# A change to a kernel

A Trainium2 kernel in raw Bass. Each change is traced through the code before it is run; then its result is given, and at the end why.

## The inputs

From the reference program:

~~~python
kernel_name = 'mk_pixart_seq_d1_seqx_r4_4d4d7d'
~~~

The reference program's inputs, by name, type and shape:

~~~text
x: float32 [4, 1024, 256]
cond_1024: float32 [4, 256]
ctx_768: float32 [4, 77, 192]
L0_xcond_ln1_w: float32 [256]
L0_xcond_ln1_b: float32 [256]
L0_xcond_g1_w: float32 [256, 256]
L0_xcond_g1_b: float32 [256]
L0_xcond_b1_w: float32 [256, 256]
L0_xcond_b1_b: float32 [256]
L0_xcond_ln2_w: float32 [256]
L0_xcond_ln2_b: float32 [256]
L0_xcond_g2_w: float32 [256, 256]
L0_xcond_g2_b: float32 [256]
L0_xcond_b2_w: float32 [256, 256]
L0_xcond_b2_b: float32 [256]
L0_xcond_sa_wq: float32 [256, 1024]
L0_xcond_sa_wkv: float32 [256, 2048]
L0_xcond_sa_wo: float32 [1024, 256]
L0_xcond_sa_bo: float32 [256]
L0_xcond_ca_lnc_w: float32 [192]
L0_xcond_ca_lnc_b: float32 [192]
L0_xcond_ca_wq: float32 [256, 1024]
L0_xcond_ca_wkv: float32 [192, 2048]
L0_xcond_ca_wo: float32 [1024, 256]
L0_xcond_ca_bo: float32 [256]
L0_xcond_ff_w1: float32 [256, 1024]
L0_xcond_ff_b1: float32 [1024]
L0_xcond_ff_w2: float32 [1024, 256]
L0_xcond_ff_b2: float32 [256]
~~~

## The kernel

This version passes the check below. Parts that the changes do not touch are left out, as marked.

~~~python
from contextlib import ExitStack
import numpy as np
import concourse.bass as bass
from concourse import mybir
F32 = mybir.dt.float32
F16 = mybir.dt.float16
ALU = mybir.AluOpType
ACT = mybir.ActivationFunctionType
AX_X = mybir.AxisListType.X
P = 128
B, N, D = 4, 1024, 256
M, DC = 77, 192
H, DH = 16, 64
MID = H * DH
HID = 4 * D
PAIRS = H // 2
TT = N // P
KD = D // P
KM = MID // P
HALF = N // 2
DH2 = 2 * DH
EPS = 1e-5
WS = 64.0
MS = 64.0
def clear_semaphores(nc, sems):
    nc.all_engine_barrier()
    nc.clear_and_free_semaphores(sems)
    nc.all_engine_barrier()
def prepare(nc, tag, consts, x_src, cond, norm, weights, xT_hi, xT_lo, context=None):
    lnw, lnb, gw, gb, bw, bb = norm
    with ExitStack() as ctx:
        def sb(name, shape, dt=F32):
            return ctx.enter_context(nc.sbuf_tensor(f"{tag}_{name}", shape, dt))
        sems = []
        ctx.callback(clear_semaphores, nc, sems)
        def sem(name):
            sems.append(nc.alloc_semaphore(f"{tag}_{name}"))
            return sems[-1]
# ... lines 39 to 56 left out
        ps_gate = ctx.enter_context(nc.psum_tensor(f"{tag}_gate", [P, 2, KD, B], F32))
        ps_t = [ctx.enter_context(nc.psum_tensor(f"{tag}_t{i}", [P, HALF], F32)) for i in range(4)]
# ... lines 59 to 61 left out
        s_x = [sem(f"s_x{b}") for b in range(B)]
# ... lines 63 to 73 left out
        VARIANCE, STEPS = 3, 8
        first_w = [0, 0] + [len(weights) * n // (B - 1) for n in range(1, B)]
        if context is not None:
# ... lines 77 to 84 left out
            ps_c = [ctx.enter_context(nc.psum_tensor(f"{tag}_c{k}", [P, HALF], F32)) for k in range(2)]
# ... lines 86 to 88 left out
        def _(sp):
            x_v = x_src.rearrange("b (t p) d -> b p t d", p=P)
            sp.dma_start(xs[:, 0], x_v[0]).then_inc(s_x[0], 16)
            sp.dma_start(ident[:], consts["identity"]).then_inc(s_ident, 16)
            for k in range(KD):
# ... lines 94 to 100 left out
            for b in range(1, B):
                sp.dma_start(xs[:, b], x_v[b]).then_inc(s_x[b], 16)
            if context is not None:
                sp.dma_start(cs[:], c_src.rearrange("b m d -> m b d")).then_inc(s_c, 16)
# ... lines 105 to 112 left out
        def _(pool):
            for b in range(B):
                for n in range(4):
                    k, h = n // 2, n % 2
                    pool.wait_ge(s_hi, 4 * b + n + 1)
                    pool.tensor_tensor(xT_lo[:, b, k, h * HALF:(h + 1) * HALF], xn[:, n, :],
                                       xT_hi[:, b, k, h * HALF:(h + 1) * HALF], ALU.subtract).then_inc(s_lo, 1)
        @block.scalar
        def _(act):
            def deviations(i):
                rows, tiles = (P, TT) if i < B else (M, B)
                at = (slice(0, rows), i, slice(0, tiles))
                act.wait_ge(s_stat, STEPS * i + VARIANCE)
                act.activation(root[at], var[at], ACT.Sqrt).then_inc(s_root, 1)
            def normalise(b):
                act.wait_ge(s_stat, STEPS * (b + 1))
                for t in range(TT):
                    ins = act.activation(xs[:, b, t, :], xs[:, b, t, :], ACT.Identity, bias=shift[:, b, t:t + 1],
                                         scale=rstd[:, b, t:t + 1])
                ins.then_inc(s_xc, 1)
# ... lines 133 to 183 left out
        def _(dve):
            def variances(i, source, tiles, rows):
                for t in range(tiles):
                    ins = dve.bn_stats(stats[0:rows, i, t, :], source[:, t, :])
                ins.then_inc(s_stat, 1)
                dve.wait_ge(s_stat, STEPS * i + 1)
                for t in range(tiles):
                    ins = dve.bn_aggr(mv[0:rows, i, t, :], stats[0:rows, i, t, :])
                ins.then_inc(s_stat, 1)
                dve.wait_ge(s_stat, STEPS * i + 2)
                dve.tensor_scalar(var[0:rows, i, 0:tiles], mv[0:rows, i, 0:tiles, 1], EPS, None,
                                  ALU.add).then_inc(s_stat, 1)
# ... lines 196 to 215 left out
                def wide(i, n):
                    return cols[:, i:i + n, :].rearrange("p i (k a) -> p (i k) a", a=1).broadcast_to([P, n * KD, B])
# ... lines 218 to 227 left out
            def context_norm():
                dve.wait_ge(s_c, 48)
                variances(B, cs, B, M)
                reciprocals(B, B, M)
                dve.wait_ge(s_stat, STEPS * (B + 1))
                for b in range(B):
                    ins = dve.tensor_scalar(cs[:, b, :], cs[:, b, :], mv[0:M, B, b, 0:1], rstd[0:M, B, b:b + 1],
                                            ALU.subtract, ALU.mult)
                ins.then_inc(s_cn, 1)
                for i, op in enumerate((ALU.mult, ALU.add)):
                    dve.wait_ge(s_cn, i + 1)
                    dve.tensor_tensor(cs[:], cs[:], crow[:, i:i + 1, :].broadcast_to([M, B, DC]), op).then_inc(s_cn, 1)
            def weights_low(b):
                for n in range(first_w[b], first_w[b + 1]):
                    src, w_hi, w_lo = weights[n]
                    rows = min(P, src.shape[0])
                    dve.wait_ge(s_whi, n + 1)
                    dve.scalar_tensor_tensor(out=w_lo[0:rows], in0=staged[0:rows, n, :], scalar=WS,
                                             in1=w_hi[0:rows], op0=ALU.mult, op1=ALU.subtract).then_inc(s_wlo, 1)
# ... lines 247 to 253 left out
            for b in range(2):
                dve.wait_ge(s_x[b], 16)
                variances(b, xs[:, b], TT, P)
                reciprocals(b, TT, P)
            tables()
            for b in range(B):
                if b + 2 < B:
                    dve.wait_ge(s_x[b + 2], 16)
                    variances(b + 2, xs[:, b + 2], TT, P)
                for n in range(4):
# ... lines 264 to 280 left out
def pair_at(j):
    if isinstance(j, int):
        return j // PAIRS % B, bass.ds(j % PAIRS * P, P)
    return (j >> 3) & (B - 1), bass.ds((j & (PAIRS - 1)) * P, P)
def split_product(pe, out, k_tiles, lhs, rhs, lhs_at, rhs_at, start=True, stop=True):
    terms = [(k, a, b) for k in k_tiles for a, b in ((0, 0), (1, 0), (0, 1))]
    for i, (k, a, b) in enumerate(terms):
        ins = pe.matmul(out, lhs[a][lhs_at(k)], rhs[b][rhs_at(k)], start=(start and i == 0),
                        stop=(stop and i == len(terms) - 1))
    return ins
def output_projection(pe, o_hi, o_lo, wo, ps_y, s_y, s_yr, b, s_ot, parts):
    o, last = (o_hi, o_lo), KM - 1
    def product(t, ks, start, stop):
        ts = slice(t * P, (t + 1) * P)
        return split_product(pe, ps_y[t % 4], ks, o, wo, lambda k: (slice(None), k, ts),
                             lambda k: (slice(None), k, slice(None)), start, stop)
# ... lines 297 to 301 left out
            pe.wait_ge(s_ot, 1 + parts * (KM * b + last) + 1)
        product(t, (last,), False, True).then_inc(s_y, 1)
    pe.wait_ge(s_ot, 1 + parts * KM * (b + 1))
    for t in range(4, TT):
        pe.wait_ge(s_yr, 1 + TT * b + t - 3)
        product(t, range(KM), True, True).then_inc(s_y, 1)
def self_attention(nc, consts, x_src, x_dst, bo, xT, wq, wk, wv, wo):
    NK = N // P
    MAXB = 4 * TT
    STEP_MAX = {1: range(0, 6), 2: range(6, 11), 3: range(11, 16), 4: range(16, 22), 5: range(22, 27),
                6: range(27, 32)}
    ident16, ropeC, ropeS, ones32 = consts["ident16"], consts["ropeC"], consts["ropeS"], consts["ones32"]
    with ExitStack() as ctx:
        def sb(name, shape, dt=F32):
            return ctx.enter_context(nc.sbuf_tensor(f"sa_{name}", shape, dt))
        def ps(name, shape):
            return ctx.enter_context(nc.psum_tensor(f"sa_{name}", shape, F32))
        def sem(name):
            return ctx.enter_context(nc.semaphore(f"sa_{name}"))
        q_hh = sb("q_hh", [P, 2, 2, N], F16)
# ... lines 322 to 327 left out
        lo = sb("lo", [P, 2, N], F16)
        v_pair = sb("v_pair", [P, 2, NK, P])
        probs = sb("probs", [P, 2, 2, N])
        acc = sb("acc", [P, 2, N])
# ... lines 332 to 335 left out
        xr = sb("xr", [P, TT, D])
# ... lines 337 to 346 left out
        s_x = sem("s_x")
        s_xb = sem("s_xb")
        s_swap = [sem("s_swapk"), sem("s_swapq")]
        s_stack = [sem("s_stackk"), sem("s_stackq")]
# ... lines 351 to 356 left out
        s_kq_r = sem("s_kq_r")
# ... lines 358 to 379 left out
        s_out = sem("s_out")
        block = ctx.enter_context(nc.Block())
        x_v = x_src.rearrange("b (t p) d -> b p t d", p=P)
        y_v = x_dst.rearrange("b (t p) d -> b p t d", p=P)
        @block.sync
        def _(sp):
            def swap(j):
                for i in range(2):
                    sp.wait_ge(s_kq_r, 4 * j + 2 * i + 2)
                    sp.dma_start(swp[0:P:2, i, :], raw[1:P:2, i, :]).then_inc(s_swap[i], 16)
                    sp.dma_start(swp[1:P:2, i, :], raw[0:P:2, i, :]).then_inc(s_swap[i], 16)
            def stack(j, par):
                for i in range(2):
                    sp.wait_ge(s_hi, 2 * j + i + 1)
                    for x in range(2):
                        mine = hi[DH * x:DH * x + DH, i, :]
                        first, second = ((k_hl[0:DH], k_h1[0:DH]), (q_hh[0:DH], q_hh[DH:P]))[i]
                        sp.dma_start(first[:, par, x, :], mine).then_inc(s_stack[i], 16)
                        sp.dma_start(second[:, par, x, :], mine).then_inc(s_stack[i], 16)
                    sp.wait_ge(s_lo, 2 * j + i + 1)
                    for x in range(2):
                        dst = (k_hl[DH:P], q_lm[0:DH])[i]
                        sp.dma_start(dst[:, par, x, :], lo[DH * x:DH * x + DH, i, :]).then_inc(s_stack[i], 16)
            sp.dma_start(bo_row[:, 0, :], bo.partition_broadcast(P)).then_inc(s_bo, 16)
            swap(0)
            sp.wait_ge(s_init, 4)
            stack(0, 0)
            swap(1)
            for b in range(B):
                if b >= 1:
                    sp.wait_ge(s_out, 16 * b)
                sp.dma_start(xr[:], x_v[b]).then_inc(s_x, 16)
                with sp.Fori(0, PAIRS // 2) as pp:
                    for par in range(2):
                        g = b * PAIRS + pp * 2 + par
                        sp.wait_ge(s_st, 1 + 2 * NK * g)
                        stack(g + 1, 1 - par)
                        swap(g + 2)
                sp.wait_ge(s_yr, 1 + TT * b + TT)
                sp.dma_start(y_v[b], xr[:]).then_inc(s_out, 16)
            sp.wait_ge(s_out, 16 * B)
            for i in range(2):
                sp.wait_ge(s_swap[i], 32 * (B * PAIRS + 2))
                sp.wait_ge(s_stack[i], 96 * (B * PAIRS + 1))
        @block.gpsimd
        def _(pool):
            def rotate(j, i, table):
                pool.wait_ge(s_swap[i], 32 * j + 32)
                if table == 0:
                    pool.tensor_tensor(raw[:, i, :], raw[:, i, :], ropeC[:, :], ALU.mult).then_inc(s_cos, 1)
                else:
                    pool.tensor_tensor(swp[:, i, :], swp[:, i, :], ropeS[:, :], ALU.mult).then_inc(s_sin, 1)
            def low(j, i):
                pool.wait_ge(s_hi, 2 * j + i + 1)
                pool.wait_ge(s_stack[i], 96 * j)
                pool.tensor_tensor(lo[:, i, :], raw[:, i, :], hi[:, i, :], ALU.subtract).then_inc(s_lo, 1)
            def add_probs(g, kt):
                pool.wait_ge(s_p, 1 + 2 * NK * g + 2 * kt + 1)
                if kt == 1:
                    before = probs[:, 0, 0, :]
                else:
                    before = acc[:, 0, :]
                    pool.wait_ge(s_acc0, (NK - 1) * g + kt - 1)
                pool.tensor_tensor(acc[:, 0, :], before, probs[:, kt % 2, 0, :], ALU.add).then_inc(s_acc0, 1)
            for i in range(2):
                rotate(1, i, 0)
                rotate(1, i, 1)
            for i in range(2):
                low(1, i)
            pool.wait_ge(s_bo, 16)
            with pool.Fori(0, B) as b:
                with pool.Fori(0, PAIRS) as p:
                    g = b * PAIRS + p
                    for kt in range(1, NK):
                        add_probs(g, kt)
                        if kt <= 4:
                            rotate(g + 2, (kt - 1) // 2, (kt - 1) % 2)
                        elif kt <= 6:
                            low(g + 2, kt - 5)
                pool.wait_ge(s_x, 16 * b + 16)
                pool.tensor_tensor(xr[:], xr[:], bo_row[:].broadcast_to([P, TT, D]), ALU.add).then_inc(s_xb, 1)
        @block.tensor
        def _(pe):
            def project(j, first):
                b, cols = pair_at(j)
                for i, w in enumerate((wk, wq)):
                    for c in range(2):
                        if i == 0:
                            for s, v in first(c):
                                pe.wait_ge(s, v)
                        else:
                            pe.wait_ge(s_kq_r, 4 * j + c + 1)
                        split_product(pe, ps_turn[c][:, :], range(KD), w, xT, lambda k: (slice(None), k, cols),
                                      lambda k, c=c: (slice(None), b, k, slice(c * HALF, (c + 1) * HALF)))\
                            .then_inc(s_kq_w, 1)
            def project_v(j):
                b, cols = pair_at(j)
                for c in range(2):
                    for q in range(4):
                        ks = slice((4 * c + q) * P, (4 * c + q + 1) * P)
                        ins = split_product(pe, ps_turn[c][:, q * P:(q + 1) * P], range(KD), xT, wv,
                                            lambda k, ks=ks: (slice(None), b, k, ks),
                                            lambda k: (slice(None), k, cols))
                    ins.then_inc(s_v_w, 1)
            def max_block(j, par, n):
                if n >= 2:
                    pe.wait_ge(s_max_r, MAXB * j + n - 1)
                x, t, c = n // (2 * TT), n // 2 % TT, n % 2
                pe.matmul(ps_turn[c][:, :], q_hh[:, par, x, t * P:(t + 1) * P],
                          k_hl[:, par, x, c * HALF:(c + 1) * HALF], start=True, stop=True).then_inc(s_max_w, 1)
            def max_rows(j, x):
                pe.wait_ge(s_z, 2 * j + x + 1)
                for c in range(2):
                    if x == 0:
                        pe.wait_ge(s_max_r, MAXB * (j + 1) - 1 + c)
                    else:
                        pe.wait_ge(s_row_r, 4 * j + c + 1)
                    for q in range(4):
                        ins = pe.matmul(ps_turn[c][0:DH + 1, q * P:(q + 1) * P], zcol[:, x, 4 * c + q, :],
                                        ident16[:, :], start=True, stop=True)
                    ins.then_inc(s_row_w, 1)
            def scores(par, x, kt, c):
                cs, ks = slice(c * HALF, (c + 1) * HALF), slice(kt * P, (kt + 1) * P)
                pe.matmul(ps_s[x][:, cs], k_hl[:, par, x, ks], q_hh[:, par, x, cs], start=True, stop=False)
                return pe.matmul(ps_s[x][:, cs], k_h1[:, par, x, ks], q_lm[:, par, x, cs], start=False, stop=True)
            def values(par, kt, c):
                cs = slice(c * HALF, (c + 1) * HALF)
                for x in range(2):
                    ins = pe.matmul(ps_o[DH * x:DH * x + DH, cs], v_pair[:, par, kt, DH * x:DH * x + DH],
                                    probs[:, kt % 2, x, cs], start=(kt == 0), stop=(kt == NK - 1))
                return ins
            project(0, lambda c: ())
            for c in range(2):
                pe.wait_ge(s_kq_r, 3 + c)
            project_v(0)
            project(1, lambda c: ((s_v_r, c + 1),))
            for i in range(2):
                pe.wait_ge(s_stack[i], 96)
            pe.wait_ge(s_kq_r, 8)
            for n in range(MAXB):
                max_block(0, 0, n)
            max_rows(0, 0)
            max_rows(0, 1)
            pe.sem_inc(s_st, 1)
            with pe.Fori(0, B) as b:
                with pe.Fori(0, PAIRS // 2) as pp:
                    for par in range(2):
                        g = b * PAIRS + pp * 2 + par
                        pe.wait_ge(s_yr, 1 + TT * b)
                        pe.wait_ge(s_row_r, 4 * (g + 1))
                        for kt in range(NK):
                            blocks = STEP_MAX.get(kt, ())
                            if kt == 1:
                                for i in range(2):
                                    pe.wait_ge(s_stack[i], 96 * (g + 2))
                                pe.wait_ge(s_kq_r, 4 * (g + 3))
                            for x in range(2):
                                if kt == 0:
                                    pe.wait_ge(s_p, 1 + 2 * NK * g)
                                else:
                                    pe.wait_ge(s_p, 1 + 2 * NK * g + 2 * (kt - 1) + x + 1)
                                for c in range(2):
                                    ins = scores(par, x, kt, c)
                                    if c == 1:
                                        ins.then_inc(s_st, 1)
                                    if 2 * x + c < len(blocks):
                                        max_block(g + 1, 1 - par, blocks[2 * x + c])
                            if kt == 0:
                                pe.wait_ge(s_sum_r, 1 + 2 * g)
                                project_v(g + 1)
                                project(g + 2, lambda c: ((s_v_r, 2 * (g + 1) + c + 1),))
                            else:
                                pe.wait_ge(s_p, 1 + 2 * NK * g + 2 * kt)
                                if kt == 1:
                                    pe.wait_ge(s_oev, 1 + g)
                                    pe.wait_ge(s_v_r, 2 * (g + 1))
                                for c in range(2):
                                    ins = values(par, kt - 1, c)
                                    if c == 1:
                                        ins.then_inc(s_pv, 1)
                                    if 4 + c < len(blocks):
                                        max_block(g + 1, 1 - par, blocks[4 + c])
                            if kt == 6:
                                max_rows(g + 1, 0)
                        max_rows(g + 1, 1)
                        pe.wait_ge(s_p, 1 + 2 * NK * (g + 1))
                        for c in range(2):
                            ins = values(par, NK - 1, c)
                        ins.then_inc(s_pv, 1)
                        pe.wait_ge(s_acc0, (NK - 1) * (g + 1))
                        pe.wait_ge(s_acc1, (NK - 1) * (g + 1))
                        for c in range(2):
                            pe.wait_ge(s_row_r, 4 * (g + 1) + 3 + c)
# ... lines 573 to 578 left out
        def _(act):
            def evacuate_kq(j, i, c):
                act.wait_ge(s_kq_w, 4 * j + 2 * i + c + 1)
                act.activation(raw[:, i, c * HALF:(c + 1) * HALF], ps_turn[c][:, :], ACT.Copy,
                               scale=1.0 / WS).then_inc(s_kq_r, 1)
            def evacuate_v(j, par):
                for c in range(2):
                    act.wait_ge(s_v_w, 2 * j + c + 1)
                    act.activation(v_pair[:, par, 4 * c:4 * c + 4, :],
                                   ps_turn[c].rearrange("p (a b) -> p a b", b=P), ACT.Copy,
                                   scale=1.0 / WS).then_inc(s_v_r, 1)
            def high(j, i):
                act.wait_ge(s_rot, 2 * j + i + 1)
                act.activation(hi[:, i, :], raw[:, i, :], ACT.Copy).then_inc(s_hi, 1)
            def row(j, par, x):
                for c in range(2):
                    act.wait_ge(s_row_w, 4 * j + 2 * x + c + 1)
                    act.activation(q_lm[DH:DH + 1, par, x, c * HALF:(c + 1) * HALF], ps_turn[c][DH:DH + 1, :],
                                   ACT.Copy).then_inc(s_row_r, 1)
            def exponentials(g, kt, x):
                act.wait_ge(s_st, 1 + 2 * NK * g + 2 * kt + x + 1)
                if kt >= 2:
                    act.wait_ge(s_pv, NK * g + kt - 1)
                    act.wait_ge((s_acc0, s_acc1)[x], (NK - 1) * g + max(1, kt - 2))
                act.activation(probs[:, kt % 2, x, :], ps_s[x][:, :], ACT.Exp, scale=float(DH) ** -0.5).then_inc(s_p, 1)
            act.sem_inc(s_p, 1)
# ... lines 605 to 616 left out
            act.wait_ge(s_init, 4)
            row(0, 0, 0)
            for i in range(2):
                act.wait_ge(s_stack[i], 96)
                high(1, i)
            row(0, 0, 1)
            with act.Fori(0, B) as b:
                with act.Fori(0, PAIRS // 2) as pp:
                    for par in range(2):
                        g = b * PAIRS + pp * 2 + par
                        p = pp * 2 + par
                        for kt in range(NK):
                            exponentials(g, kt, 0)
                            exponentials(g, kt, 1)
                            if kt == 0:
                                evacuate_v(g + 1, 1 - par)
                                for i in range(2):
                                    act.wait_ge(s_lo, 2 * (g + 1) + i + 1)
                                    for c in range(2):
                                        evacuate_kq(g + 2, i, c)
                            if kt in (3, 5):
                                i = (kt - 3) // 2
                                act.wait_ge(s_stack[i], 96 * (g + 2))
                                high(g + 2, i)
                            if kt == 6:
                                row(g + 1, 1 - par, 0)
                        row(g + 1, 1 - par, 1)
                        act.wait_ge(s_pv, NK * (g + 1))
                        act.wait_ge(s_ot, 1 + 2 * g)
                        act.activation(o_pair[:], ps_o[:], ACT.Copy).then_inc(s_oev, 1)
                        for c in range(2):
                            act.wait_ge(s_sum_w, 2 * g + c + 1)
                            act.activation(inv[:, c * HALF:(c + 1) * HALF], ps_turn[c][:, :], ACT.Copy).then_inc(s_sum_r, 1)
        @block.vector
        def _(dve):
            def rotated(j, i):
                dve.wait_ge(s_sin, 2 * j + i + 1)
                dve.wait_ge(s_cos, 2 * j + i + 1)
                dve.tensor_tensor(raw[:, i, :], raw[:, i, :], swp[:, i, :], ALU.add).then_inc(s_rot, 1)
            def maximum(j, n):
                x, t, c = n // (2 * TT), n // 2 % TT, n % 2
                dve.wait_ge(s_max_w, MAXB * j + n + 1)
                dve.reduce_max(mx[:, x, c, t:t + 1], ps_turn[c][:, :], AX_X).then_inc(s_max_r, 1)
                if n % (2 * TT) == 2 * TT - 1:
                    dve.wait_ge(s_max_r, MAXB * j + n + 1)
                    dve.tensor_tensor(mc[:, x, :], mx[:, x, 0, :], mx[:, x, 1, :], ALU.max).then_inc(s_mc, 1)
                    dve.wait_ge(s_mc, 2 * j + x + 1)
                    dve.tensor_scalar(zcol[:, x, :, DH], mc[:, x, :], -1.0 / MS, None, ALU.mult).then_inc(s_z, 1)
            def add_probs(g, kt):
                dve.wait_ge(s_p, 1 + 2 * NK * g + 2 * kt + 2)
                if kt == 1:
                    before = probs[:, 0, 1, :]
                else:
                    before = acc[:, 1, :]
                    dve.wait_ge(s_acc1, (NK - 1) * g + kt - 1)
                dve.tensor_tensor(acc[:, 1, :], before, probs[:, kt % 2, 1, :], ALU.add).then_inc(s_acc1, 1)
            dve.sem_inc(s_ot, 1)
# ... lines 674 to 679 left out
            for i in range(2):
                dve.wait_ge(s_swap[i], 32)
                dve.tensor_tensor(raw[:, i, :], raw[:, i, :], ropeC[:, :], ALU.mult).then_inc(s_cos, 1)
                dve.tensor_tensor(swp[:, i, :], swp[:, i, :], ropeS[:, :], ALU.mult).then_inc(s_sin, 1)
                rotated(0, i)
            for i in range(2):
                dve.wait_ge(s_hi, i + 1)
                dve.tensor_tensor(lo[:, i, :], raw[:, i, :], hi[:, i, :], ALU.subtract).then_inc(s_lo, 1)
            for n in range(MAXB // 2):
                maximum(0, n)
            rotated(1, 0)
            rotated(1, 1)
            for n in range(MAXB // 2, MAXB):
                maximum(0, n)
            with dve.Fori(0, B) as b:
                with dve.Fori(0, PAIRS) as p:
                    g = b * PAIRS + p
                    for kt in range(1, NK):
                        blocks = STEP_MAX.get(kt, ())
                        for n in blocks[:4]:
                            maximum(g + 1, n)
                        if kt >= 2:
                            add_probs(g, kt - 1)
                        for n in blocks[4:]:
                            maximum(g + 1, n)
                        if kt in (3, 5):
                            rotated(g + 2, (kt - 3) // 2)
                    add_probs(g, NK - 1)
                    for c in range(2):
                        n, cs = 2 * g + c + 1, slice(c * HALF, (c + 1) * HALF)
                        dve.wait_ge(s_sum_r, 1 + n)
                        dve.reciprocal(inv[:, cs], inv[:, cs]).then_inc(s_inv, 1)
                        dve.wait_ge(s_inv, n)
                        dve.wait_ge(s_oev, 1 + g + 1)
                        dve.tensor_tensor(o_pair[:, cs], o_pair[:, cs], inv[:, cs], ALU.mult).then_inc(s_div, 1)
                        dve.wait_ge(s_div, n)
# ... lines 716 to 719 left out
                for t in range(TT):
                    dve.wait_ge(s_y, TT * b + t + 1)
                    dve.scalar_tensor_tensor(out=xr[:, t, :], in0=ps_y[t % 4], scalar=1.0 / WS, in1=xr[:, t, :],
                                             op0=ALU.mult, op1=ALU.add).then_inc(s_yr, 1)
def project_context(nc, consts, cT, wk, wv, k_hh, k_lo, v_all):
    ropeC, ropeS = consts["ropeC"], consts["ropeS"]
    PH = PAIRS // 2
    with ExitStack() as ctx:
        def sb(name, shape, dt=F32):
            return ctx.enter_context(nc.sbuf_tensor(f"cv_{name}", shape, dt))
        sems = []
        ctx.callback(clear_semaphores, nc, sems)
        def sem(name):
            sems.append(nc.alloc_semaphore(f"cv_{name}"))
            return sems[-1]
# ... lines 735 to 739 left out
        banks = [ctx.enter_context(nc.psum_tensor(f"cv_bank{i}", [P, HALF], F32)) for i in range(8)]
# ... lines 741 to 750 left out
        s_stack = sem("s_stack")
        block = ctx.enter_context(nc.Block())
        def half(n):
            return slice(n * PH, (n + 1) * PH)
        @block.sync
        def _(sp):
# ... lines 757 to 760 left out
            for n in range(2):
                sp.wait_ge(s_hi, n + 1)
                for x in range(2):
                    for dst in (k_hh[0:DH], k_hh[DH:P]):
                        sp.dma_start(dst[:, half(n), x], hi[DH * x:DH * x + DH, half(n)]).then_inc(s_stack, 16)
                sp.wait_ge(s_lo, n + 1)
                for x in range(2):
                    sp.dma_start(k_lo[:, half(n), x], lo[DH * x:DH * x + DH, half(n)]).then_inc(s_stack, 16)
            sp.wait_ge(s_stack, 16 * 12)
        @block.tensor
        def _(pe):
            for pair in range(PAIRS):
                split_product(pe, banks[pair][:, 0:B * M].rearrange("p (b m) -> p b m", m=M), range(KD), wk, cT,
                              lambda k: (slice(None), k, slice(pair * P, (pair + 1) * P)),
                              lambda k: (slice(None), slice(None), k, slice(0, M))).then_inc(s_k_w, 1)
            for n in range(2 * B):
                b, cs = n // 2, slice(n % 2 * HALF, (n % 2 + 1) * HALF)
                pe.wait_ge(s_k_r, n + 1)
                split_product(pe, banks[n][0:M, :], range(KD), cT, wv, lambda k: (slice(None), b, k, slice(0, M)),
                              lambda k: (slice(None), k, cs)).then_inc(s_v_w, 1)
# ... lines 781 to 796 left out
            def rows(buffer, n):
                return buffer[:, half(n)].rearrange("p a b m -> p (a b) m")
            def table(rope):
                return rope[:, 0:M].rearrange("p (a m) -> p a m", a=1).broadcast_to([P, PH * B, M])
# ... lines 801 to 812 left out
def cross_attention(nc, consts, x_src, x_dst, bo, xT, k_hh, k_lo, v_all, wq, wo):
    ropeC, ropeS = consts["ropeC"], consts["ropeS"]
    with ExitStack() as ctx:
        def sb(name, shape, dt=F32):
            return ctx.enter_context(nc.sbuf_tensor(f"ca_{name}", shape, dt))
        def ps(name, shape):
            return ctx.enter_context(nc.psum_tensor(f"ca_{name}", shape, F32))
        def sem(name):
            return ctx.enter_context(nc.semaphore(f"ca_{name}"))
# ... lines 822 to 836 left out
        xr = sb("xr", [P, TT, D])
# ... lines 838 to 845 left out
        s_x = sem("s_x")
        s_xb = sem("s_xb")
        s_swap = [sem(f"s_swap{par}") for par in range(2)]
        s_stack = [sem(f"s_stack{par}") for par in range(2)]
# ... lines 850 to 872 left out
        s_out = sem("s_out")
        block = ctx.enter_context(nc.Block())
        x_v = x_src.rearrange("b (t p) d -> b p t d", p=P)
        y_v = x_dst.rearrange("b (t p) d -> b p t d", p=P)
        @block.sync
        def _(sp):
            def swap(j, par):
                sp.wait_ge(s_q_r, 2 * j + 2)
                sp.dma_start(swp[0:P:2, par, :], raw[1:P:2, par, :]).then_inc(s_swap[par], 16)
                sp.dma_start(swp[1:P:2, par, :], raw[0:P:2, par, :]).then_inc(s_swap[par], 16)
            def stack(j, par):
                sp.wait_ge(s_hi, j + 1)
                for x in range(2):
                    sp.dma_start(q_hl[0:DH, par, x, :], hi[DH * x:DH * x + DH, :]).then_inc(s_stack[par], 16)
                sp.wait_ge(s_lo, j + 1)
                for x in range(2):
                    sp.dma_start(q_hl[DH:P, par, x, :], lo[DH * x:DH * x + DH, :]).then_inc(s_stack[par], 16)
            sp.dma_start(bo_row[:, 0, :], bo.partition_broadcast(P)).then_inc(s_bo, 16)
            sp.dma_start(ident[:], consts["identity"]).then_inc(s_ident, 16)
            swap(0, 0)
            swap(1, 1)
            stack(0, 0)
            stack(1, 1)
            swap(2, 0)
            for b in range(B):
                if b >= 1:
                    sp.wait_ge(s_out, 16 * b)
                sp.dma_start(xr[:], x_v[b]).then_inc(s_x, 16)
                with sp.Fori(0, PAIRS // 2) as pp:
                    for par in range(2):
                        g = b * PAIRS + pp * 2 + par
                        stack(g + 2, par)
                        swap(g + 3, 1 - par)
                sp.wait_ge(s_yr, 1 + TT * b + TT)
                sp.dma_start(y_v[b], xr[:]).then_inc(s_out, 16)
            sp.wait_ge(s_out, 16 * B)
            for par in range(2):
                sp.wait_ge(s_swap[par], 32 * (B * PAIRS // 2 + 2 - par))
                sp.wait_ge(s_stack[par], 64 * (B * PAIRS // 2 + 1))
        @block.gpsimd
        def _(pool):
            def rotate(j, par, used=None):
                if used is not None:
                    pool.wait_ge(s_lo, used)
                pool.wait_ge(s_q_r, 2 * j + 2)
                pool.tensor_tensor(rot[:, par, :], raw[:, par, :], ropeC[:, :], ALU.mult).then_inc(s_cos, 1)
                pool.wait_ge(s_swap[par], 32 * (j >> 1) + 32)
                pool.tensor_tensor(swp[:, par, :], swp[:, par, :], ropeS[:, :], ALU.mult).then_inc(s_sin, 1)
            def normalise(j, par):
                pool.wait_ge(s_inv, 2 * j + 2)
                pool.tensor_tensor(e[:, par, 1], e[:, par, 1],
                                   inv[:, par, 1, :].rearrange("p (t a) -> p t a", a=1).broadcast_to([P, TT, M]),
                                   ALU.mult).then_inc(s_prob1, 1)
            def pick_values(j, par):
                b, cols = pair_at(j)
                pool.tensor_copy(v_pair[:, par, :], v_all[:, b, cols]).then_inc(s_v, 1)
# ... lines 929 to 933 left out
            with pool.Fori(0, B) as b:
                with pool.Fori(0, PAIRS // 2) as pp:
                    for par in range(2):
# ... lines 937 to 940 left out
                        rotate(g + 3, 1 - par, g + 2)
                pool.wait_ge(s_x, 16 * b + 16)
                pool.tensor_tensor(xr[:], xr[:], bo_row[:].broadcast_to([P, TT, D]), ALU.add).then_inc(s_xb, 1)
        @block.tensor
        def _(pe):
            def project(j, c):
                b, cols = pair_at(j)
                split_product(pe, ps_turn[c][:, :], range(KD), wq, xT, lambda k: (slice(None), k, cols),
                              lambda k: (slice(None), b, k, slice(c * HALF, (c + 1) * HALF))).then_inc(s_q_w, 1)
            def scores(j, par, x):
                b, pair = (j >> 3) & (B - 1), j & (PAIRS - 1)
                for t in range(TT):
                    ts = slice(t * P, (t + 1) * P)
                    pe.matmul(ps_sc[:, t, 0:M], q_hl[:, par, x, ts], k_hh[:, pair, x, b, :], start=True, stop=False)
                    ins = pe.matmul(ps_sc[:, t, 0:M], q_hl[0:DH, par, x, ts], k_lo[:, pair, x, b, :],
                                    start=False, stop=True)
                ins.then_inc(s_sc_w, 1)
            def transposes(par, x):
                for t in range(TT):
                    ins = pe.transpose(ps_pt[0:M, t * P:(t + 1) * P], e[:, par, x, t, :], ident[:, :])
                ins.then_inc(s_pt_w, 1)
            for j in range(3):
                for c in range(2):
                    if j >= 1:
                        pe.wait_ge(s_q_r, 2 * (j - 1) + c + 1)
                    project(j, c)
            pe.wait_ge(s_stack[0], 64)
            scores(0, 0, 0)
            pe.wait_ge(s_sc_r, 1)
# ... lines 970 to 972 left out
            def values(g, par):
                pe.wait_ge(s_v, g + 1)
                pe.wait_ge(s_ot, 1 + g)
                pe.wait_ge(s_pt_r, 1 + 2 * g + 2)
                for c in range(2):
                    for x in range(2):
                        cs = slice(c * HALF, (c + 1) * HALF)
                        ins = pe.matmul(ps_o[DH * x:DH * x + DH, cs], v_pair[:, par, DH * x:DH * x + DH],
                                        pT[:, x, cs], start=True, stop=True)
                ins.then_inc(s_pv, 1)
            def iteration(b, p, par, first=False):
                g = b * PAIRS + p
                pe.wait_ge(s_stack[1 - par], 64 * (((g + 1) >> 1) + 1))
                pe.wait_ge(s_sc_r, 2 * (g + 1))
                scores(g + 1, 1 - par, 0)
# ... lines 988 to 1011 left out
        def _(act):
            def evacuate(j, par, c):
                act.wait_ge(s_q_w, 2 * j + c + 1)
                act.activation(raw[:, par, c * HALF:(c + 1) * HALF], ps_turn[c][:, :], ACT.Copy,
                               scale=1.0 / WS).then_inc(s_q_r, 1)
            def high(j, par):
                act.wait_ge(s_rot, j + 1)
                act.activation(hi[:], rot[:, par, :], ACT.Copy).then_inc(s_hi, 1)
            def exponentials(j, par, x):
                act.wait_ge(s_sc_r, 2 * j + x + 1)
                act.activation(e[:, par, x], e[:, par, x], ACT.Exp, scale=float(DH) ** -0.5).then_inc(s_e, 1)
            def untranspose(g, x):
                act.wait_ge(s_pt_w, 2 * g + x + 1)
                act.activation(pT[:, x, :], ps_pt[0:M, :], ACT.Copy).then_inc(s_pt_r, 1)
# ... lines 1026 to 1031 left out
            for c in range(2):
                evacuate(2, 0, c)
            act.wait_ge(s_stack[0], 64)
            high(1, 1)
            exponentials(0, 0, 0)
            exponentials(0, 0, 1)
            def split_output(g, p):
                act.wait_ge(s_pv, 1 + g + 1)
                act.activation(o_hi[:, p, :], ps_o[:], ACT.Copy).then_inc(s_ohi, 1)
            def iteration(g, p, par, first=False):
                if not first:
                    split_output(g - 1, p - 1)
                act.wait_ge(s_stack[1 - par], 64 * (((g + 1) >> 1) + 1))
                high(g + 2, par)
                act.wait_ge(s_pv, 1 + g)
# ... lines 1047 to 1061 left out
        def _(dve):
            def rotated(j, par):
                dve.wait_ge(s_sin, j + 1)
                dve.wait_ge(s_cos, j + 1)
                dve.tensor_tensor(rot[:, par, :], rot[:, par, :], swp[:, par, :], ALU.add).then_inc(s_rot, 1)
            def low(j, par):
                dve.wait_ge(s_hi, j + 1)
                dve.tensor_tensor(lo[:], rot[:, par, :], hi[:], ALU.subtract).then_inc(s_lo, 1)
            def shift(j, par, x):
                dve.wait_ge(s_sc_w, 2 * j + x + 1)
                dve.reduce_max(mx[:, x, :], ps_sc[:, :, 0:M], AX_X).then_inc(s_mx, 1)
                dve.wait_ge(s_mx, 2 * j + x + 1)
                dve.tensor_tensor(e[:, par, x], ps_sc[:, :, 0:M],
                                  mx[:, x, :].rearrange("p (t a) -> p t a", a=1).broadcast_to([P, TT, M]),
                                  ALU.subtract).then_inc(s_sc_r, 1)
            def totals(j, par, x):
                dve.wait_ge(s_e, 2 * j + x + 1)
                dve.reduce_sum(total[:, x, :], e[:, par, x], AX_X).then_inc(s_total, 1)
                dve.wait_ge(s_total, 2 * j + x + 1)
                dve.reciprocal(inv[:, par, x, :], total[:, x, :]).then_inc(s_inv, 1)
                if x == 0:
                    dve.wait_ge(s_inv, 2 * j + 1)
                    dve.tensor_tensor(e[:, par, 0], e[:, par, 0],
                                      inv[:, par, 0, :].rearrange("p (t a) -> p t a", a=1).broadcast_to([P, TT, M]),
                                      ALU.mult).then_inc(s_prob0, 1)
            dve.sem_inc(s_ot, 1)
            dve.sem_inc(s_yr, 1)
            for j in range(2):
                rotated(j, j)
                if j == 1:
                    dve.wait_ge(s_stack[0], 64)
                low(j, j)
            shift(0, 0, 0)
            shift(0, 0, 1)
            totals(0, 0, 0)
            def split_output(g, p):
                dve.wait_ge(s_ohi, g + 1)
                dve.tensor_tensor(o_lo[:, p, :], ps_o[:], o_hi[:, p, :], ALU.subtract).then_inc(s_ot, 1)
            def iteration(g, p, par, first=False):
                shift(g + 1, 1 - par, 0)
                rotated(g + 2, par)
                totals(g, par, 1)
                if not first:
                    split_output(g - 1, p - 1)
                dve.wait_ge(s_stack[1 - par], 64 * (((g + 1) >> 1) + 1))
                low(g + 2, par)
                shift(g + 1, 1 - par, 1)
                totals(g + 1, 1 - par, 0)
# ... lines 1110 to 1121 left out
def feed_forward(nc, tag, x_src, x_dst, b1, b2, xT, w1, w2):
    with ExitStack() as ctx:
        def sb(name, shape, dt=F32):
            return ctx.enter_context(nc.sbuf_tensor(f"{tag}_{name}", shape, dt))
        def sem(name):
            return ctx.enter_context(nc.semaphore(f"{tag}_{name}"))
# ... lines 1128 to 1130 left out
        xr = sb("xr", [P, 2, TT, D])
        b1_col = sb("b1_col", [P, KM])
        b2_row = sb("b2_row", [P, 1, D])
        ps_h = [ctx.enter_context(nc.psum_tensor(f"{tag}_ps_h{i}", [P, N], F32)) for i in range(2)]
        ps_y = [ctx.enter_context(nc.psum_tensor(f"{tag}_ps_y{i}", [P, HALF], F32)) for i in range(4)]
        s_b = sem("s_b")
        s_x = [sem("s_x0"), sem("s_x1")]
# ... lines 1138 to 1144 left out
        s_out = sem("s_out")
        block = ctx.enter_context(nc.Block())
        x_v = x_src.rearrange("b (t p) d -> b p t d", p=P)
        y_v = x_dst.rearrange("b (t p) d -> b p t d", p=P)
        @block.sync
        def _(sp):
            sp.dma_start(b1_col[:], b1.rearrange("(k p) -> p k", p=P),
                         allow_slow_non_contiguous=True).then_inc(s_b, 16)
            sp.dma_start(b2_row[:, 0, :], b2.partition_broadcast(P)).then_inc(s_b, 16)
            sp.dma_start(xr[:, 0], x_v[0]).then_inc(s_x[0], 16)
            for b in range(B):
                if b + 1 < B:
                    if b >= 1:
                        sp.wait_ge(s_out, 16 * b)
                    sp.dma_start(xr[:, 1 - b % 2], x_v[b + 1]).then_inc(s_x[1 - b % 2], 16)
                sp.wait_ge(s_yr, 1 + TT * b + TT)
                sp.dma_start(y_v[b], xr[:, b % 2]).then_inc(s_out, 16)
            sp.wait_ge(s_out, 16 * B)
        @block.tensor
        def _(pe):
# ... lines 1165 to 1179 left out
        def _(act):
            act.sem_inc(s_g, 1)
            act.wait_ge(s_b, 32)
            with act.Fori(0, B) as b:
                for m in range(KM):
                    act.wait_ge(s_h, KM * b + m + 1)
                    if m >= 2:
                        act.wait_ge(s_lo, 1 + KM * b + m - 1)
                    act.activation(hid[:, m % 2, :], ps_h[m % 2][:, :], ACT.Gelu, bias=b1_col[:, m:m + 1],
                                   scale=1.0 / WS).then_inc(s_g, 1)
        @block.vector
        def _(dve):
# ... lines 1192 to 1194 left out
            with dve.Fori(0, B // 2) as bb:
                for par in range(2):
                    b = bb * 2 + par
                    dve.wait_ge(s_x[par], 16 * bb + 16)
                    dve.tensor_tensor(xr[:, par], xr[:, par], b2_row[:].broadcast_to([P, TT, D]),
                                      ALU.add).then_inc(s_xb, 1)
# ... lines 1201 to 1208 left out
                    for t in range(TT):
                        dve.wait_ge(s_y, TT * b + t + 1)
                        dve.scalar_tensor_tensor(out=xr[:, par, t, :], in0=ps_y[t % 4][:, 0:D], scalar=1.0 / WS,
                                                 in1=xr[:, par, t, :], op0=ALU.mult, op1=ALU.add).then_inc(s_yr, 1)
def load_constants(nc, consts, cosines, sines):
    with ExitStack() as ctx:
        ident = ctx.enter_context(nc.sbuf_tensor("const_ident", [P, P], F32))
        s_load = ctx.enter_context(nc.semaphore("const_load"))
        s_made = ctx.enter_context(nc.semaphore("const_made"))
        block = ctx.enter_context(nc.Block())
        @block.sync
        def _(sp):
            sp.dma_start(ident[:], consts["identity"]).then_inc(s_load, 16)
            sp.dma_start(consts["ropeC"][:], cosines).then_inc(s_load, 16)
            sp.dma_start(consts["ropeS"][:], sines).then_inc(s_load, 16)
            sp.wait_ge(s_load, 48)
        @block.vector
        def _(dve):
            dve.memset(consts["ones32"][:], 1.0).then_inc(s_made, 1)
            dve.wait_ge(s_load, 48)
            dve.tensor_copy(consts["ident16"][:], ident[:]).then_inc(s_made, 1)
def program(nc, a, identity, cosines, sines, out):
    with ExitStack() as top:
        def keep(name, shape, dt=F32):
            return top.enter_context(nc.sbuf_tensor(name, shape, dt))
        consts = {"identity": identity, "ident16": keep("ident16", [P, P], F16),
                  "ropeC": keep("ropeC", [P, N]), "ropeS": keep("ropeS", [P, N]), "ones32": keep("ones32", [P, DH])}
        x1 = nc.dram_tensor("x_after_self", (B, N, D), F32, kind="Internal").ap()
        x2 = nc.dram_tensor("x_after_cross", (B, N, D), F32, kind="Internal").ap()
        xT = (keep("xT_hi", [P, B, KD, N], F16), keep("xT_lo", [P, B, KD, N], F16))
        load_constants(nc, consts, cosines, sines)
        def units(src, pair, width):
            hi, lo = pair
            rows = src.shape[0]
            if width == N:
                return [(src[k * P:min(rows, (k + 1) * P), :], hi[:, k, :], lo[:, k, :]) for k in range(-(-rows // P))]
            n = N // width
            return [(src[k * P:(k + n) * P, :].rearrange("(k p) n -> p k n", p=P),
                     hi[:, k:k + n, :].rearrange("p k n -> p (k n)"), lo[:, k:k + n, :].rearrange("p k n -> p (k n)"))
                    for k in range(0, rows // P, n)]
        def split_pair(ctx, name, k, width):
            return tuple(ctx.enter_context(nc.sbuf_tensor(f"{name}_{part}", [P, k, width], F16)) for part in ("hi", "lo"))
        norm1 = [a[n] for n in ("ln1_w", "ln1_b", "g1_w", "g1_b", "b1_w", "b1_b")]
        norm2 = [a[n] for n in ("ln2_w", "ln2_b", "g2_w", "g2_b", "b2_w", "b2_b")]
        for tag, src in (("sa", a["x"]), ("ca", x1)):
            with ExitStack() as ctx:
# ... lines 1255 to 1262 left out
                else:
                    cT = tuple(ctx.enter_context(nc.sbuf_tensor(f"cT_{part}", [P, B, KD, M], F16))
# ... lines 1265 to 1267 left out
                    k_hh, k_lo = (ctx.enter_context(nc.sbuf_tensor(n, [rows, PAIRS, 2, B, M], F16))
                                  for n, rows in (("k_hh", P), ("k_lo", DH)))
                    v_all = ctx.enter_context(nc.sbuf_tensor("v_all", [M, B, MID], F32))
# ... lines 1271 to 1278 left out
def rope_tables():
    inv = (np.float32(1.0) / np.float32(10000.0) ** (np.arange(0, DH, 2, dtype=np.float32) / np.float32(DH)))
    ang = inv.astype(np.float32)[:, None] * np.arange(N, dtype=np.float32)[None, :]
    rows = np.arange(P) % DH // 2
    sign = np.where(np.arange(P) % 2 == 0, -1.0, 1.0).astype(np.float32)[:, None]
    return np.cos(ang)[rows].astype(np.float32), (np.sin(ang)[rows] * sign).astype(np.float32)
def kernel(**inputs):
# ... lines 1286 to 1291 left out
    aps = {name: nc.dram_tensor(f"in_{name}", v.shape, mybir.dt.from_np(v.dtype), kind="ExternalInput").ap()
           for name, v in arrays.items()}
    out = nc.dram_tensor("out_x", (B, N, D), F32, kind="ExternalOutput").ap()
# ... lines 1295 to 1299 left out
~~~

## The check

Each version is built for the chip and then run in the instruction-level simulator with its race detector on. The run must end, and the outputs must be finite and agree with the reference within bounds. A version can fail by a data race, a semaphore race, a deadlock, NaN or inf, wrong values, a read of memory that it has not written, or a refusal by the build. The simulator fills memory that was never written with NaN and refuses most reads of bytes that still belong to an earlier tile.

## Change 1, to the kernel above

~~~diff
--- before.py
+++ after.py
@@ -308,8 +308,8 @@
 def self_attention(nc, consts, x_src, x_dst, bo, xT, wq, wk, wv, wo):
     NK = N // P
     MAXB = 4 * TT
-    STEP_MAX = {1: range(0, 6), 2: range(6, 11), 3: range(11, 16), 4: range(16, 22), 5: range(22, 27),
-                6: range(27, 32)}
+    STEP_MAX = {1: range(0, 6), 2: range(6, 11), 3: range(11, 15), 4: range(15, 20), 5: range(20, 25),
+                6: range(25, 30), 7: range(30, 32)}
     ident16, ropeC, ropeS, ones32 = consts["ident16"], consts["ropeC"], consts["ropeS"], consts["ones32"]
     with ExitStack() as ctx:
         def sb(name, shape, dt=F32):
@@ -406,15 +406,15 @@
             stack(0, 0)
             swap(1)
             for b in range(B):
-                if b >= 1:
-                    sp.wait_ge(s_out, 16 * b)
-                sp.dma_start(xr[:], x_v[b]).then_inc(s_x, 16)
                 with sp.Fori(0, PAIRS // 2) as pp:
                     for par in range(2):
                         g = b * PAIRS + pp * 2 + par
                         sp.wait_ge(s_st, 1 + 2 * NK * g)
                         stack(g + 1, 1 - par)
                         swap(g + 2)
+                if b >= 1:
+                    sp.wait_ge(s_out, 16 * b)
+                sp.dma_start(xr[:], x_v[b]).then_inc(s_x, 16)
                 sp.wait_ge(s_yr, 1 + TT * b + TT)
                 sp.dma_start(y_v[b], xr[:]).then_inc(s_out, 16)
             sp.wait_ge(s_out, 16 * B)
@@ -454,8 +454,10 @@
                         add_probs(g, kt)
                         if kt <= 4:
                             rotate(g + 2, (kt - 1) // 2, (kt - 1) % 2)
-                        elif kt <= 6:
-                            low(g + 2, kt - 5)
+                        elif kt == 5:
+                            low(g + 2, 0)
+                        elif kt == 7:
+                            low(g + 2, 1)
                 pool.wait_ge(s_x, 16 * b + 16)
                 pool.tensor_tensor(xr[:], xr[:], bo_row[:].broadcast_to([P, TT, D]), ALU.add).then_inc(s_xb, 1)
         @block.tensor
@@ -529,10 +531,6 @@
                         pe.wait_ge(s_row_r, 4 * (g + 1))
                         for kt in range(NK):
                             blocks = STEP_MAX.get(kt, ())
-                            if kt == 1:
-                                for i in range(2):
-                                    pe.wait_ge(s_stack[i], 96 * (g + 2))
-                                pe.wait_ge(s_kq_r, 4 * (g + 3))
                             for x in range(2):
                                 if kt == 0:
                                     pe.wait_ge(s_p, 1 + 2 * NK * g)
@@ -542,8 +540,14 @@
                                     ins = scores(par, x, kt, c)
                                     if c == 1:
                                         ins.then_inc(s_st, 1)
+                                    if kt == 1 and x == 0 and c == 0:
+                                        for i in range(2):
+                                            pe.wait_ge(s_stack[i], 96 * (g + 2))
+                                        pe.wait_ge(s_kq_r, 4 * (g + 3))
                                     if 2 * x + c < len(blocks):
                                         max_block(g + 1, 1 - par, blocks[2 * x + c])
+                            if kt == NK - 1:
+                                max_rows(g + 1, 0)
                             if kt == 0:
                                 pe.wait_ge(s_sum_r, 1 + 2 * g)
                                 project_v(g + 1)
@@ -559,8 +563,6 @@
                                         ins.then_inc(s_pv, 1)
                                     if 4 + c < len(blocks):
                                         max_block(g + 1, 1 - par, blocks[4 + c])
-                            if kt == 6:
-                                max_rows(g + 1, 0)
                         max_rows(g + 1, 1)
                         pe.wait_ge(s_p, 1 + 2 * NK * (g + 1))
                         for c in range(2):
@@ -634,13 +636,13 @@
                                     act.wait_ge(s_lo, 2 * (g + 1) + i + 1)
                                     for c in range(2):
                                         evacuate_kq(g + 2, i, c)
-                            if kt in (3, 5):
-                                i = (kt - 3) // 2
-                                act.wait_ge(s_stack[i], 96 * (g + 2))
-                                high(g + 2, i)
-                            if kt == 6:
-                                row(g + 1, 1 - par, 0)
+                            if kt == 3:
+                                act.wait_ge(s_stack[0], 96 * (g + 2))
+                                high(g + 2, 0)
+                        row(g + 1, 1 - par, 0)
                         row(g + 1, 1 - par, 1)
+                        act.wait_ge(s_stack[1], 96 * (g + 2))
+                        high(g + 2, 1)
                         act.wait_ge(s_pv, NK * (g + 1))
                         act.wait_ge(s_ot, 1 + 2 * g)
                         act.activation(o_pair[:], ps_o[:], ACT.Copy).then_inc(s_oev, 1)
@@ -702,8 +704,8 @@
                             add_probs(g, kt - 1)
                         for n in blocks[4:]:
                             maximum(g + 1, n)
-                        if kt in (3, 5):
-                            rotated(g + 2, (kt - 3) // 2)
+                        if kt in (3, 7):
+                            rotated(g + 2, (kt - 3) // 4)
                     add_probs(g, NK - 1)
                     for c in range(2):
                         n, cs = 2 * g + c + 1, slice(c * HALF, (c + 1) * HALF)
@@ -895,14 +897,14 @@
             stack(1, 1)
             swap(2, 0)
             for b in range(B):
-                if b >= 1:
-                    sp.wait_ge(s_out, 16 * b)
-                sp.dma_start(xr[:], x_v[b]).then_inc(s_x, 16)
                 with sp.Fori(0, PAIRS // 2) as pp:
                     for par in range(2):
                         g = b * PAIRS + pp * 2 + par
                         stack(g + 2, par)
                         swap(g + 3, 1 - par)
+                if b >= 1:
+                    sp.wait_ge(s_out, 16 * b)
+                sp.dma_start(xr[:], x_v[b]).then_inc(s_x, 16)
                 sp.wait_ge(s_yr, 1 + TT * b + TT)
                 sp.dma_start(y_v[b], xr[:]).then_inc(s_out, 16)
             sp.wait_ge(s_out, 16 * B)
~~~

### Trace

1. The hunks, in diff order.
- `STEP_MAX`: 32 maximum blocks go to kt 1..7 as 0-5, 6-10, 11-14, 15-19, 20-24, 25-29, 30-31. Touches `ps_turn`, `s_max_w`, `s_max_r`, `mx`.
- Self-attention sync: the `xr` load and its `s_out` wait go after the pair loop (`s_x`).
- Pool: `low(g+2,1)` moves from kt 6 to kt 7 (`lo`, `s_lo`).
- PE: the `s_stack` and `s_kq_r` waits move from before the first kt=1 scores matmul pair to after it.
- PE: `max_rows(g+1,0)` moves from after the kt=6 values to after the kt=7 scores, before `values(par,6,c)`.
- ACT: `row(g+1,·,0)` and `high(g+2,1)` go to after the kt loop.
- DVE: `rotated(g+2,1)` goes from kt 5 to kt 7; `(kt-3)//4` gives 0 and 1.
- Cross-attention sync: the same `xr` move.

2. Are all 32 blocks issued and read once, in order? The range sizes are 6+5+4+5+5+5+2 = 32. PE has four slots beside scores and two beside values. At kt=3, four blocks fill the scores slots; at kt=4, block 19 takes values slot 4; at kt=7, blocks 30 and 31 take slots 0 and 1. DVE's `range(1, NK)` includes 7 and reads `blocks[:4]`, then `blocks[4:]`, so both orders are ascending.

3. Is a `ps_turn` bank overwritten early? Block n uses bank n%2 and waits `MAXB * j + n - 1`, which is the read of block n-2. Block 30 waits for block 28, read by DVE at kt=6. Block 31 waits for block 29, also kt=6. Blocks 0 and 1 have no such wait; they rely on `pe.wait_ge(s_kq_r, 4 * (g + 3))`, which still precedes block 0 in its new place. At g=0 the value is 12, the count after both halves of K and Q of projection 2 have left the banks.

4. Does the first kt=1 scores pair need the moved waits? It writes `ps_s[0]` under the `s_p` wait for `exponentials(g,0,0)`, and reads `k_hl`, `q_hh`, `k_h1`, `q_lm` at `par`. The stack in flight fills `1 - par`. The `par` stack was waited for one trip earlier (at g=0, by `s_stack[i] >= 96`), and the row by `s_row_r >= 4(g+1)`. Only max_block needs the new stack, and it comes after the wait.

5. `max_rows(g+1,0)` at kt=7: bank 0 needs `s_max_r >= MAXB*(g+2)-1`, block 30 read; bank 1 needs block 31 read. Both blocks were issued earlier in the same kt=7. DVE reads them before `add_probs(g,6)`. `s_z` for x=0 comes from block 15 at kt=4. Could this block PE for ever? DVE's preceding kt=6 work waits for exponentials(5,1) and blocks 25-29, none of which needs values(6). The wait ends.

6. Can the later ACT row form a cycle? ACT runs exponentials(7,0) and (7,1) first. They need the kt=7 scores, `s_pv >= 8g+6` (values(5), issued at PE kt=6), and `s_acc* >= 7g+5` (add 5: DVE kt=6, Pool kt=5). Neither of the two waits for values(6). ACT then reads the x=0 rows. PE issues values(6) after exponentials(6,1), then `max_rows(g+1,1)` waits `s_row_r` 4(g+1)+1 and +2, exactly the x=0 evacuations. ACT row x=1 gives 4(g+1)+3 and +4, on which the sum matmuls wait. Order is kept on both banks, so no two engines share one. The sum matmuls themselves are partly left out, but their row waits are printed.

7. Is `zcol` overwritten too soon? Slot x=0 is read later now, at kt=7 of g. Its next write is after block 15 of trip g+1, whose `s_max_w` is posted by a later PE matmul; the Trainium skill's TensorE page says matmuls complete in program order. That orders the rewrite.

8. The delayed Q chain, g=0. Pool rotates i=1 at kt 3 and 4; DVE `rotated(2,1)` at kt=7 waits `s_sin` and `s_cos` of 6 and posts `s_rot` 6. ACT waits `s_stack[1] >= 192` (stack 1 finished, so `hi[:,1]` is free), then `s_rot >= 6`, and posts `s_hi` 6. Pool at kt=7 waits `s_hi >= 6` and `s_stack[1] >= 192`, and posts `s_lo` 6. At g=1 kt=0, ACT waits `s_lo >= 5`, then 6, before `evacuate_kq(3,·)` overwrites `raw`.

9. Could swap(3) overwrite `swp[:,1]` before `rotated(2,1)` reads it? swap(3) waits `s_kq_r` 4·3+4 = 16, which follows the evacuation, which follows `s_lo` 6, `s_hi` 6 and `s_rot` 6. Transitively ordered, without a direct wait.

10. Does the stack of g+2 meet a stale `hi` or `lo`? It runs in sync trip g+1, and waits `s_hi >= 2(g+2)+i+1` and `s_lo` likewise. It may post on `s_stack[1]` while Pool is still at its `96*(g+2)` wait; that threshold was already full when ACT's high passed, so later increments do not decide it. The count is the full sum of all earlier DMAs, and later ones cannot fill it early because they need that `s_hi`.

11. Does deferring Pool's low hang anything? low(g+2,1) needs ACT's end-of-trip high, which needs rows and `s_rot`. DVE reaches rotated at kt=7 after add 6; Pool has by then done its rotations, at kt 1-4. PE's tail waits `s_acc0 >= 7(g+1)`, posted by Pool's add 7, which precedes low. No edge goes back. A middle trip, g=15: the high waits are `s_rot` 36 and `s_stack[1]` 1632, with stack 16 issued in sync trip 15; both come. Last, g=31: stack(32) gives 96·33 = 3168, matching both ACT's wait and the final sync wait; swap(33) gives 32·34. Pool's last low posts `s_lo` 68 and nobody needs it further.

12. The self-attention `xr` load. After the last pair, sync has issued stack(8b+8) and swap(8b+9). Pool reaches `wait_ge(s_x, 16*b+16)` only after rotate(8b+9,1), which itself waits for that swap, so both sync jobs are already behind. The bias add then posts `s_xb`. For b≥1, `s_out >= 16*b` still stands before the load, so the store has finished reading `xr`. The DVE lines before the accumulation into `xr` are left out and unchanged.

13. The cross-attention load. stack(g+2) and swap(g+3) precede it. Pool's `rotate(g+3, 1-par, g+2)` waits for that swap's `s_swap` inside the pair loop, before Pool's `s_x` wait, so the load depends on nothing Pool posts after `s_x`. The `s_out` wait moves with the load. Engine loops are partly left out (iteration), so other `s_x` users cannot be seen; none is printed.

14. Operands: no new buffer, shape, dtype or partition start. Pool's moved `low` touches only SBUF `raw`, `hi`, `lo`; the moved ACT ops keep their operands.

15. Weighing: no fault is found. The riskiest access is the next trip's evacuation into `raw[:,1]` against the late low; `act.wait_ge(s_lo, 2 * (g + 1) + i + 1)` closes it. The riskiest liveness point is max_rows ahead of values(6); DVE's reads of 30 and 31 before add 6 close it. The version is forecast to pass, with the unseen cross-attention lines as the residual doubt.

Verdict before the run: it passes the check (chance of passing: 91 in 100).

### Result

The version passed the check.

## Why change 1 passed

A near version deadlocked:

~~~text
DeadlockException: Deadlock detected!
simulate(): machine quiescent with 23 timeline(s) still parked — deadlock:
  core 0 I-1073: parked on SemWait { wait: SyncWait { sync_type: semaphore, id: 128, ant_name: Some("sa_s_p"), wait_mode: sem_ge_reg, wait_value: None, wait_reg: Some("Pool_tmp_1069") }, receive_overhead_ns: 8 }
  core 0 I-1877: parked on SemWait { wait: SyncWait { sync_type: semaphore, id: 120, ant_name: Some("sa_s_max_r"), wait_mode: sem_ge_reg, wait_value: None, wait_reg: Some("PE_tmp_1874") }, receive_overhead_ns: 29 }
[cut]
~~~

From that version to this one:

~~~diff
--- before.py
+++ after.py
@@ -547,4 +547,6 @@
                                     if 2 * x + c < len(blocks):
                                         max_block(g + 1, 1 - par, blocks[2 * x + c])
+                            if kt == NK - 1:
+                                max_rows(g + 1, 0)
                             if kt == 0:
                                 pe.wait_ge(s_sum_r, 1 + 2 * g)
@@ -562,6 +564,4 @@
                                     if 4 + c < len(blocks):
                                         max_block(g + 1, 1 - par, blocks[4 + c])
-                            if kt == 6:
-                                max_rows(g + 1, 0)
                         max_rows(g + 1, 1)
                         pe.wait_ge(s_p, 1 + 2 * NK * (g + 1))
@@ -640,6 +640,5 @@
                                 act.wait_ge(s_stack[0], 96 * (g + 2))
                                 high(g + 2, 0)
-                            if kt == 6:
-                                row(g + 1, 1 - par, 0)
+                        row(g + 1, 1 - par, 0)
                         row(g + 1, 1 - par, 1)
                         act.wait_ge(s_stack[1], 96 * (g + 2))
~~~

The easiest thing to break was the point where PE starts `max_rows(g + 1, 0)`. Its first wait on a bank is `pe.wait_ge(s_max_r, MAXB * (j + 1) - 1 + c)`. For g=0, j=1 and c=0 this asks for 63, the count once DVE has read block 30. `STEP_MAX` now puts blocks 30 and 31 in `7: range(30, 32)`, so after kt=6 only 30 blocks of j=1 have been issued and `s_max_r` can reach 62 at most.

The near version called `max_rows` under `if kt == 6:`. PE therefore waited for reads of blocks that PE itself issues later, at kt=7. This rule comes from the code: an in-order queue cannot pass a wait whose increment depends on its own later instruction. The message fits. One waiter is parked on `sa_s_max_r` through `PE_tmp_1874`, and Pool is parked on `sa_s_p`. The message prints no trip or value, so g=0 and c=0 are likely rather than stated.

The passing version calls it under `if kt == NK - 1:`, after the loop that issues both blocks. DVE reads them through `blocks[:4]` before `add_probs(g, 6)`, so 63 and 64 arrive. The ACT `row` move follows the same shift. By the printed waits, leaving `row` at kt=6 would not close a cycle by itself, since the kt=7 scores need only `exponentials(g, 6, x)` (not run).

The trace in hindsight. The forecast was right. Step 5 decided it: both blocks are issued earlier in the same kt=7, and DVE's reads of them need nothing from `values(par, 6, c)`. Step 6 completes it on the ACT side: `exponentials(g, 7, x)` asks for `s_pv` 8g+6 and the sums 7g+5, all posted without values(6). Step 6 leaned on left-out lines for the sum matmuls, step 12 for the DVE lines before the accumulation, and step 13 for the cross-attention iterations. The pass settles in the simulator the doubt about unseen `s_x` or `s_xb` users blocking the later `xr` loads. It settles nothing about the chip.

To carry over. When work blocks are moved to later loop steps, recompute the count each wait on the issuing engine expects, and check that every block behind that count is issued before the wait in that engine's own order.
